# First graph layer: per-slot interleaving of the aggregation and hidden-projection pipeline across the tensor, vector and scalar engines, with changed start and tail

A Trainium2 kernel in raw Bass, reviewed for correctness before it was run.

## The reference

~~~python
import numpy as np
import jax
import jax.numpy as jnp
def _softmax(x, axis=-1):
    return jax.nn.softmax(x, axis=axis)
def _gelu(x):
    return jax.nn.gelu(x, approximate=True)
def _silu(x):
    return jax.nn.silu(x)
def _sigmoid(x):
    return jax.nn.sigmoid(x)
def _layernorm(x, axis=-1, eps=1e-05):
    m = jnp.mean(x, axis=axis, keepdims=True)
    v = jnp.var(x, axis=axis, keepdims=True)
    return (x - m) / jnp.sqrt(v + eps)
def _scatter_add(tgt, idx, src, axis=0):
    return tgt.at[idx].add(src)
def _segment_sum(src, seg, n):
    return jax.ops.segment_sum(src, seg, n)
kernel_name = 'mk_adj_resnorm_d4_adj_r2_0cf339'
def setup_inputs(seed: int=0):
    np.random.seed(seed)
    _w = jnp.asarray
    def _rec_inputs():
        import jax
        import jax.numpy as jnp
        _gk = jax.random.key(seed)
        x = -0.0003929 + 0.9999 * jax.random.normal(jax.random.fold_in(_gk, 1), (32, 256, 128), jnp.float32)
        _a = jax.random.bernoulli(jax.random.fold_in(_gk, 2), 0.0078125, (256, 256))
        _a = jnp.logical_or(_a, jnp.swapaxes(_a, -1, -2))
        _a = jnp.logical_or(_a, jnp.eye(256, dtype=bool))
        _af = _a.astype(jnp.float32)
        _af = _af * jax.random.uniform(jax.random.fold_in(_gk, 3), (256, 256), jnp.float32, 0.05, 1)
        adj = _af
        return (x, adj)
    x, adj = _rec_inputs()
    def _L0_gnn_setup():
        import jax, jax.numpy as jnp
        import numpy as np
        EPS = 1e-05
        def _batchnorm(x, gamma, beta):
            mu = jnp.mean(x, axis=0)
            var = jnp.var(x, axis=0)
            return (x - mu) * jax.lax.rsqrt(var + EPS) * gamma + beta
        key = jax.random.key(seed)
        ks = jax.random.split(key, 4)
        b, n, d, h, o = (32, 1024, 128, 256, 128)
        features = jax.random.normal(ks[0], (b, n, d), dtype=jnp.float32)
        A = jax.random.uniform(ks[1], (n, n), dtype=jnp.float32)
        lim1 = float(np.sqrt(6.0 / (d + h)))
        W1 = jax.random.uniform(ks[2], (h, d), minval=-lim1, maxval=lim1, dtype=jnp.float32)
        b1 = jnp.zeros((h,), jnp.float32)
        lim2 = float(np.sqrt(6.0 / (h + o)))
        W2 = jax.random.uniform(ks[3], (o, h), minval=-lim2, maxval=lim2, dtype=jnp.float32)
        b2 = jnp.zeros((o,), jnp.float32)
        g1 = jnp.ones((h,), jnp.float32)
        be1 = jnp.zeros((h,), jnp.float32)
        g2 = jnp.ones((o,), jnp.float32)
        be2 = jnp.zeros((o,), jnp.float32)
        return {'features': features, 'A': A, 'W1': W1, 'b1': b1, 'g1': g1, 'be1': be1, 'W2': W2, 'b2': b2, 'g2': g2, 'be2': be2}
    _L0_gnn_all = _L0_gnn_setup()
    _L0_gnn_in = {k: v for k, v in _L0_gnn_all.items() if k in ('W1', 'b1', 'g1', 'be1', 'W2', 'b2', 'g2', 'be2')}
    del _L0_gnn_all
    def _L1_gnn_setup():
        import jax, jax.numpy as jnp
        import numpy as np
        BT, N, D, HEADS, E = (512, 64, 128, 4, 256)
        LRELU_SLOPE = 0.2
        EPS = 1e-08
        key = jax.random.key(seed)
        ks = jax.random.split(key, 8)
        d = D
        return {'H': jax.random.normal(ks[0], (BT, N, d), jnp.float32), 'W_lin': jax.random.normal(ks[1], (d, d), jnp.float32) / np.sqrt(d).astype(np.float32), 'W_val': jax.random.normal(ks[2], (d, d), jnp.float32) / np.sqrt(d).astype(np.float32), 'a': jax.random.normal(ks[3], (HEADS, d // HEADS), jnp.float32), 'W_out': jax.random.normal(ks[4], (d, d), jnp.float32) / np.sqrt(d).astype(np.float32), 'A0': jax.random.uniform(ks[5], (N, N), jnp.float32), 'src': jax.random.randint(ks[6], (E,), 0, N, jnp.int32), 'dst': jax.random.randint(ks[7], (E,), 0, N, jnp.int32)}
    _L1_gnn_all = _L1_gnn_setup()
    _L1_gnn_in = {k: v for k, v in _L1_gnn_all.items() if k in ('W_lin', 'W_val', 'a', 'W_out', 'src', 'dst')}
    del _L1_gnn_all
    def _L2_gnn_setup():
        import jax, jax.numpy as jnp
        import numpy as np
        N = 2048
        NFEAT, NHID, NCLASS = (128, 256, 128)
        B = 4
        def _slconv(x, adj, S, W):
            support = jnp.einsum('bnf,fh->bnh', x, W)
            weighting = adj * S
            return jnp.einsum('nm,bmh->bnh', weighting, support)
        key = jax.random.key(seed)
        ks = jax.random.split(key, 6)
        x = jax.random.normal(ks[0], (B, N, NFEAT), dtype=jnp.float32)
        adj = jax.random.uniform(ks[1], (N, N), dtype=jnp.float32)
        S = jnp.ones((N, N), dtype=jnp.float32)
        W1 = jax.random.normal(ks[2], (NFEAT, NHID), dtype=jnp.float32) / np.sqrt(NFEAT)
        W2 = jax.random.normal(ks[3], (NHID, 2 * NHID), dtype=jnp.float32) / np.sqrt(NHID)
        W3 = jax.random.normal(ks[4], (2 * NHID, NCLASS), dtype=jnp.float32) / np.sqrt(2 * NHID)
        return {'x': x, 'adj': adj, 'S': S, 'W1': W1, 'W2': W2, 'W3': W3}
    _L2_gnn_all = _L2_gnn_setup()
    _L2_gnn_in = {k: v for k, v in _L2_gnn_all.items() if k in ('W1', 'W2', 'W3')}
    del _L2_gnn_all
    def _L3_gnn_setup():
        import jax, jax.numpy as jnp
        import numpy as np
        ALPHA = 0.2
        key = jax.random.key(seed)
        k1, k2, k3, k4 = jax.random.split(key, 4)
        B, N, Fin, Fout = (8, 1024, 128, 128)
        h = jax.random.normal(k1, (B, N, Fin), dtype=jnp.float32)
        adj = jax.random.randint(k2, (N, N), 0, 2).astype(jnp.float32)
        adj = jnp.maximum(adj, jnp.eye(N, dtype=jnp.float32))
        def xavier(k, shape, gain=1.414):
            fan_in, fan_out = (shape[0], shape[1])
            a = gain * np.sqrt(6.0 / (fan_in + fan_out))
            return jax.random.uniform(k, shape, dtype=jnp.float32, minval=-a, maxval=a)
        W = xavier(k3, (Fin, Fout))
        a = xavier(k4, (2 * Fout, 1))
        return {'h': h, 'adj_matrix': adj, 'W': W, 'a': a}
    _L3_gnn_all = _L3_gnn_setup()
    _L3_gnn_in = {k: v for k, v in _L3_gnn_all.items() if k in ('W', 'a')}
    del _L3_gnn_all
    return {'x': x, 'adj': adj, 'L0_gnn_W1': _L0_gnn_in['W1'], 'L0_gnn_b1': _L0_gnn_in['b1'], 'L0_gnn_g1': _L0_gnn_in['g1'], 'L0_gnn_be1': _L0_gnn_in['be1'], 'L0_gnn_W2': _L0_gnn_in['W2'], 'L0_gnn_b2': _L0_gnn_in['b2'], 'L0_gnn_g2': _L0_gnn_in['g2'], 'L0_gnn_be2': _L0_gnn_in['be2'], 'L1_gnn_W_lin': _L1_gnn_in['W_lin'], 'L1_gnn_W_val': _L1_gnn_in['W_val'], 'L1_gnn_a': _L1_gnn_in['a'], 'L1_gnn_W_out': _L1_gnn_in['W_out'], 'L1_gnn_src': _L1_gnn_in['src'], 'L1_gnn_dst': _L1_gnn_in['dst'], 'L2_gnn_W1': _L2_gnn_in['W1'], 'L2_gnn_W2': _L2_gnn_in['W2'], 'L2_gnn_W3': _L2_gnn_in['W3'], 'L3_gnn_W': _L3_gnn_in['W'], 'L3_gnn_a': _L3_gnn_in['a']}
def reference(x, adj, L0_gnn_W1, L0_gnn_b1, L0_gnn_g1, L0_gnn_be1, L0_gnn_W2, L0_gnn_b2, L0_gnn_g2, L0_gnn_be2, L1_gnn_W_lin, L1_gnn_W_val, L1_gnn_a, L1_gnn_W_out, L1_gnn_src, L1_gnn_dst, L2_gnn_W1, L2_gnn_W2, L2_gnn_W3, L3_gnn_W, L3_gnn_a):
    import jax
    import jax.numpy as jnp
    def _L0_gnn_ref(features, A, W1, b1, g1, be1, W2, b2, g2, be2):
        import jax, jax.numpy as jnp
        import numpy as np
        EPS = 1e-05
        def _batchnorm(x, gamma, beta):
            mu = jnp.mean(x, axis=0)
            var = jnp.var(x, axis=0)
            return (x - mu) * jax.lax.rsqrt(var + EPS) * gamma + beta
        b, n, d = features.shape
        A_norm = A + jnp.eye(n, dtype=A.dtype)
        deg = jnp.sum(A_norm, axis=0) + jnp.sum(A_norm, axis=1) - jnp.diagonal(A_norm)
        dinv = jax.lax.rsqrt(deg)
        A_hat = A_norm * dinv[:, None] * dinv[None, :]
        agg = jnp.einsum('nm,bmd->bnd', A_hat, features)
        x = agg.reshape(-1, d)
        h = jax.nn.relu(_batchnorm(x @ W1.T + b1, g1, be1))
        out = h @ W2.T + b2
        out = _batchnorm(out, g2, be2)
        return out.reshape(b, n, -1)
    def _L1_gnn_ref(H, W_lin, W_val, a, W_out, A0, src, dst):
        import jax, jax.numpy as jnp
        import numpy as np
        BT, N, D, HEADS, E = (512, 64, 128, 4, 256)
        LRELU_SLOPE = 0.2
        EPS = 1e-08
        bt, n, d = H.shape
        h, dh = a.shape
        Xq = (H @ W_lin.T).reshape(bt, n, h, dh)
        Xv = (H @ W_val.T).reshape(bt, n, h, dh)
        Qs = Xq[:, src]
        Kt = Xq[:, dst]
        e = jnp.einsum('behd,hd->beh', jax.nn.leaky_relu(Qs + Kt, LRELU_SLOPE), a)
        e = e + jnp.log(A0[src, dst] + EPS)[None, :, None]
        e_t = e.transpose(1, 0, 2)
        m = jax.ops.segment_max(e_t, src, num_segments=n)
        ex = jnp.exp(e_t - m[src])
        denom = jax.ops.segment_sum(ex, src, num_segments=n)
        attn = ex / denom[src]
        Vt = Xv[:, dst].transpose(1, 0, 2, 3)
        Y = jax.ops.segment_sum(attn[..., None] * Vt, src, num_segments=n)
        Y = Y.transpose(1, 0, 2, 3).reshape(bt, n, d)
        return Y @ W_out.T
    def _L2_gnn_ref(x, adj, S, W1, W2, W3):
        import jax, jax.numpy as jnp
        import numpy as np
        N = 2048
        NFEAT, NHID, NCLASS = (128, 256, 128)
        B = 4
        def _slconv(x, adj, S, W):
            support = jnp.einsum('bnf,fh->bnh', x, W)
            weighting = adj * S
            return jnp.einsum('nm,bmh->bnh', weighting, support)
        h = jax.nn.relu(_slconv(x, adj, S, W1))
        h = jax.nn.relu(_slconv(h, adj, S, W2))
        return _slconv(h, adj, S, W3)
    def _L3_gnn_ref(h, adj_matrix, W, a):
        import jax, jax.numpy as jnp
        import numpy as np
        ALPHA = 0.2
        Fout = W.shape[1]
        Wh = jnp.einsum('bnf,fo->bno', h, W)
        a1, a2 = (a[:Fout, 0], a[Fout:, 0])
        s1 = Wh @ a1
        s2 = Wh @ a2
        e = s1[:, :, None] + s2[:, None, :]
        e = jnp.where(e >= 0, e, ALPHA * e)
        e = jnp.where(adj_matrix[None] == 0, -jnp.inf, e)
        attention = jax.nn.softmax(e, axis=-1)
        h_prime = jnp.einsum('bij,bjo->bio', attention, Wh)
        return h_prime
    x = _layernorm(x + _L0_gnn_ref(x, adj, L0_gnn_W1, L0_gnn_b1, L0_gnn_g1, L0_gnn_be1, L0_gnn_W2, L0_gnn_b2, L0_gnn_g2, L0_gnn_be2), axis=-1)
    x = _layernorm(x + _L1_gnn_ref(x, L1_gnn_W_lin, L1_gnn_W_val, L1_gnn_a, L1_gnn_W_out, adj, L1_gnn_src, L1_gnn_dst), axis=-1)
    x = _layernorm(x + _L2_gnn_ref(x, adj, adj, L2_gnn_W1, L2_gnn_W2, L2_gnn_W3), axis=-1)
    x = _layernorm(x + _L3_gnn_ref(x, adj, L3_gnn_W, L3_gnn_a), axis=-1)
    return x
_drawn_inputs = setup_inputs
def setup_inputs(seed=0):
    import zlib
    import numpy as np
    out = dict(_drawn_inputs(seed))
    spreads = {'L0_gnn_b1': (0.0, 0.1),
     'L0_gnn_g1': (1.0, 0.2),
     'L0_gnn_be1': (0.0, 0.1),
     'L0_gnn_b2': (0.0, 0.1),
     'L0_gnn_g2': (1.0, 0.2),
     'L0_gnn_be2': (0.0, 0.1)}
    factors = {}
    for name, (base, spread) in spreads.items():
        noise = np.random.default_rng([zlib.crc32(name.encode()), seed]).standard_normal(out[name].shape)
        drawn = base * np.exp(spread * noise) if base else spread * noise
        out[name] = jnp.asarray(drawn.astype(out[name].dtype))
    for name, factor in factors.items():
        out[name] = (out[name] * factor).astype(out[name].dtype)
    return out
~~~

## The kernel before

This version passed the check below.

Parts that the change does not touch are left out, as marked.

~~~python
from contextlib import ExitStack
import concourse.bass as bass
from concourse import mybir
F32 = mybir.dt.float32
F32R = mybir.dt.float32r
I32 = mybir.dt.int32
ALU = mybir.AluOpType
ACT = mybir.ActivationFunctionType
AX_X = mybir.AxisListType.X
P = 128
B, N, D = 32, 256, 128
T = N // P
E = 256
ET = E // P
HEADS = 4
DH = D // HEADS
H0 = 256
H2A, H2B = 256, 512
GA, GB = H2A // P, H2B // P
Q = B // 2
IT = Q // 2
W = 2 * N
BN_EPS = 1e-5
LN_EPS = 1e-5
LOG_EPS = 1e-8
SLOPE = 0.2
BIG = 1e30
def build(nc, x, adj, adj_t, w1_t, w2_t, bn_cols, wv_t, wq_t, a_head, wo_t, src,
          dst, edge_cols, l2w1, l2w2, l2w3, l3w, l3a, l3w_t, out):
    ctx = ExitStack()
    with ctx:
        def sb(name, shape, dt=F32, scope=ctx):
            return scope.enter_context(nc.sbuf_tensor(name, shape, dt))
        def sem(name):
            return ctx.enter_context(nc.semaphore(name))
        def hilo(name, shape, scope=ctx):
            return sb(name + "_hi", shape, F32R, scope), sb(name + "_lo", shape, F32R, scope)
        psum = ctx.enter_context(nc.psum_tensor("psum", [P, 8, 512], F32))
# ... lines 39 to 134 left out
        def ln_stats(dve, y, p, ln):
            wait_apart(dve, dc, ln.added, 2 * p + 2)
            for s in range(2):
                for k in range(4):
                    i = dve.bn_stats(ln.st[:, s, k, :], y(s, k // 2, k % 2))
            i.then_inc(ln.stats, 2)
            wait_apart(dve, dc, ln.stats, 2 * p + 2)
            for s in range(2):
                for k in range(4):
# ... lines 144 to 171 left out
        def ln_scale(act, y, p, s, ln):
# ... lines 173 to 176 left out
            i.then_inc(ln.done, 1)
        def three(pe, o, lhs, rhs, start, stop):
            pe.matmul(o, lhs[0], rhs[0], start=start, stop=False)
            pe.matmul(o, lhs[0], rhs[1], start=False, stop=False)
# ... lines 181 to 268 left out
        SMALL = 4
        HALF = P // 2
        SM_STEPS, SM_EXP, SM_RESULT = 10, 5, 9
        block = ctx.enter_context(nc.Block())
        @block.sync
        def _(sp):
            sp.dma_start(adj_sb, adj.rearrange("(t p) m -> p t m", p=P)).then_inc(s_adj, 16)
            sp.dma_start(adjt_sb, adj_t.rearrange("(t p) m -> p t m", p=P)).then_inc(s_adj, 16)
            def load_x(s, q, to):
                sp.dma_start(xin[:, s, 0, :, :], x_nat[:, 0, bass.ds(2 * q, 2), :]).then_inc(to[s], 16)
                sp.dma_start(xin[:, s, 1, :, :], x_nat[:, 1, bass.ds(2 * q, 2), :]).then_inc(to[s], 16)
            load_x(0, 0, x_in)
            load_x(1, 1, x_in)
# ... lines 282 to 288 left out
            with sp.Fori(1, IT) as p:
                for s in range(2):
                    sp.wait_ge(x0_lo, 2 * p + s - 1)
                    load_x(s, 2 * p + s, x_in)
            sp.wait_ge(x0_lo, Q)
            load_x(0, 0, x_in2)
            load_x(1, 1, x_in2)
# ... lines 296 to 320 left out
        def _(pool):
# ... lines 322 to 333 left out
            pool.iota(iota_row[:], pattern=[[1, N]], base=0, channel_multiplier=0,
                      allow_small_or_imprecise_dtypes=True).then_inc(pz, 1)
            pool.iota(iota_col[:], pattern=[[P, T]], base=0, channel_multiplier=1,
                      allow_small_or_imprecise_dtypes=True).then_inc(pz, 1)
            pool.memset(log_eps[:], LOG_EPS).then_inc(pz, 1)
            pool.memset(mhalf[:], -0.5).then_inc(pz, 1)
# ... lines 340 to 375 left out
            pool.tensor_scalar(mask[:], adj_sb, 0.0, -BIG, ALU.is_equal, ALU.mult)
            pool.tensor_tensor(wgt[1][:], sq[:], wgt[0][:], ALU.subtract).then_inc(wgt_ready, 1)
            pool.wait_ge(sorted_out, 1)
            for t in range(T):
# ... lines 380 to 394 left out
            def split_x1(p, s, first):
# ... lines 396 to 400 left out
                wait_apart(pool, pz, x1_hi, q + 1)
                pool.tensor_tensor(x1s[1][:, s], xn[:, q], x1s[0][:, s], ALU.subtract).then_inc(x1_lo, 1)
            ln_power(pool, 0, ln0)
            for s in range(2):
# ... lines 405 to 412 left out
            def weigh(s, q, first):
                if not first:
                    pool.wait_ge(wv_lo_ok, q - 1)
                v = vall[:, :, bass.ds(2 * q, 2), :].rearrange("p t j (h c) -> p t (j h) c", c=DH)
# ... lines 417 to 421 left out
            def split_x(p, s, first):
                q = 2 * p + s
                pool.wait_ge(ln1.done, q + 1)
                if not first:
                    pool.wait_ge(pt_done, q - 1)
                pool.tensor_copy(xs[0][:, s], xn[:, q]).then_inc(xs_hi, 1)
                wait_apart(pool, pz, xs_hi, q + 1)
                pool.tensor_tensor(xs[1][:, s], xn[:, q], xs[0][:, s], ALU.subtract).then_inc(xs_lo, 1)
            def split_x3(p, first):
                for s in range(2):
                    q = 2 * p + s
                    pool.wait_ge(ln2.done, q + 1)
                    if not first:
                        pool.wait_ge(ax_done, q - 1)
                    pool.tensor_copy(x3_hi[:, s], xn[:, q]).then_inc(x3_hi_ok, 1)
                    wait_apart(pool, pz, x3_hi_ok, q + 1)
                    pool.tensor_tensor(x3_lo[:, s], xn[:, q], x3_hi[:, s], ALU.subtract).then_inc(x3_lo_ok, 1)
            def step(p, two_ahead=True, ahead=True, behind=True, two_behind=True):
                if two_ahead:
                    for s in range(2):
# ... lines 442 to 446 left out
                if behind:
                    split_x3(p - 1, not two_behind)
                if ahead:
                    split_x(p + 1, 0, False)
# ... lines 451 to 455 left out
            for s in range(2):
                weigh(s, s, True)
            for s in range(2):
                weigh(s, 2 + s, False)
            ln_power(pool, 0, ln1)
            for s in range(2):
                split_x(0, s, True)
            step(0, behind=False, two_behind=False)
            step(1, two_behind=False)
            pool.wait_ge(ve_out, Q)
            pool.wait_ge(sm, 2 * SM_STEPS)
            with pool.Fori(2, IT - 2) as p:
                step(p)
            step(IT - 2, two_ahead=False)
            def end_power(s):
                pool.wait_ge(ln0.var, IT + s + 1)
                pool.tensor_tensor(ln0.r[:, s], ln0.v[:, s], mhalf[:, 0:4], ALU.pow).then_inc(ln0.rstd, 1)
            def fin_power(s, j):
                pool.wait_ge(ln1.var, IT + 2 * s + j + 1)
                pool.tensor_tensor(ln1.r[:, s, j::2], ln1.v[:, s, j::2], mhalf[:, 0:2], ALU.pow).then_inc(ln1.rstd, 1)
            ln_power(pool, IT - 2, ln2)
            ln_power(pool, IT - 3, ln3)
            end_power(0)
            end_power(1)
            ln_power(pool, IT - 2, ln3)
            for s in range(2):
                for j in range(2):
                    fin_power(s, j)
        @block.vector
        def _(dve):
            steps = [0]
            def link(ins):
                steps[0] += 1
                ins.then_inc(dc, 1)
                dve.wait_ge(dc, steps[0])
            dve.wait_ge(pz, 4)
            dve.wait_ge(s_adj, 32)
            for t in range(T):
                blk = slice(t * P, (t + 1) * P)
                dve.scalar_tensor_tensor(out=degm[:, t, :], in0=adj_sb[:, t, :], scalar=1.0, in1=adjt_sb[:, t, :],
                                         op0=ALU.mult, op1=ALU.add, accum_out=degc[:, 0, t:t + 1])
                i = dve.scalar_tensor_tensor(out=prod[:, t, blk], in0=adj_sb[:, t, blk], scalar=1.0, in1=ident[:],
                                             op0=ALU.mult, op1=ALU.mult, accum_out=degc[:, 1, t:t + 1])
            link(i)
            dve.tensor_tensor(degc[:, 2, :], degc[:, 0, :], degc[:, 1, :], ALU.subtract).then_inc(deg_ready, 1)
            dve.wait_ge(at_ready, 1)
            for t in range(T):
                blk = slice(t * P, (t + 1) * P)
                i = dve.tensor_tensor(at1[:, t, blk], at1[:, t, blk], ident[:], ALU.add)
            link(i)
            dve.wait_ge(deg_root, 1)
            dve.reciprocal(dinv[:], root[:]).then_inc(dinv_ready, 1)
            dve.wait_ge(dinv_spread, 1)
            for t in range(T):
                i = dve.scalar_tensor_tensor(out=at1[:, t, :], in0=at1[:, t, :], scalar=dinv[:, t:t + 1],
                                             in1=bank(0)[:, 0, 0:N], op0=ALU.mult, op1=ALU.mult)
            link(i)
            link(dve.tensor_copy(a_hat[0][:], at1[:]))
            dve.tensor_tensor(a_hat[1][:], at1[:], a_hat[0][:], ALU.subtract).then_inc(a_hat_ready, 1)
            def x0_low(p):
                for s in range(2):
                    dve.wait_ge(x0_hi, 2 * p + s + 1)
                    dve.tensor_tensor(x0[1][:, s], xin[:, s], x0[0][:, s], ALU.subtract).then_inc(x0_lo, 1)
            def agg_low(p):
                for s in range(2):
                    dve.wait_ge(agg_hi, 2 * p + s + 1)
                    dve.tensor_tensor(aggt[1][:, s, :], bank(s)[:, 0, :], aggt[0][:, s, :], ALU.subtract).then_inc(agg_lo, 1)
            def h_stats(p):
                for s in range(2):
                    q = 2 * p + s
                    wait_apart(dve, dc, h_out, q + 1)
                    for k in range(H0 // P):
                        i = dve.bn_stats(bst1[:, k, q, :], hraw[:, k, q, :])
                    i.then_inc(h_stat, 1)
            x0_low(0)
            dve.wait_ge(s_small, 16 * SMALL)
            link(dve.tensor_copy(w1t[0][:], w1_raw[:]))
            dve.tensor_tensor(w1t[1][:], w1_raw[:], w1t[0][:], ALU.subtract)
            agg_low(0)
            dve.wait_ge(keys_compared, 1)
            dve.tensor_reduce(rank[:], less[:], AX_X, ALU.add).then_inc(ranks_ready, 1)
            x0_low(1)
            with dve.Fori(1, IT - 1) as p:
                agg_low(p)
                x0_low(p + 1)
                h_stats(p - 1)
            agg_low(IT - 1)
            h_stats(IT - 2)
            h_stats(IT - 1)
            dve.wait_ge(h_stat, Q)
            cs = [0]
            def bn_link(ins):
                cs[0] += 1
                ins.then_inc(bn_chain, 1)
                dve.wait_ge(bn_chain, cs[0])
            def coefficients(ks, stats, bias, gamma, beta, turn):
                mean, rstd, scale, shift = (bco[:, c, ks] for c in range(4))
                for n, k in enumerate(range(ks.start, ks.stop)):
                    i = dve.bn_aggr(bagg[:, k, :], stats[n])
                i.then_inc(bn_var, 1)
                dve.wait_ge(bn_var, turn)
                if turn == 2:
                    dve.tensor_scalar(bagg[:, ks, 1], bagg[:, ks, 1], BN_EPS, None, ALU.add).then_inc(bn_eps, 1)
                bn_link(dve.tensor_tensor(mean, bagg[:, ks, 0], bias, ALU.add))
                if turn == 2:
                    dve.tensor_copy(oraw[:, Q - 1, :], bank(1)[:, 0, :]).then_inc(o_out, 1)
                bn_link(dve.tensor_tensor(shift, bias, mean, ALU.subtract))
                dve.wait_ge(bn_root, turn)
                if turn == 1:
                    bn_link(dve.reciprocal(rstd, rstd))
                bn_link(dve.tensor_tensor(scale, rstd, gamma, ALU.mult))
                bn_link(dve.tensor_tensor(shift, shift, scale, ALU.mult))
                return dve.tensor_tensor(shift, shift, beta, ALU.add)
            coefficients(slice(0, 2), [bst1[:, k].rearrange("p q c -> p (q c)") for k in range(2)],
                         bnp[:, 0:2], bnp[:, 2:4], bnp[:, 4:6], 1).then_inc(bn1_ready, 1)
            def o_stats(p, s):
                q = 2 * p + s
                dve.wait_ge(o_done, q + 1)
                dve.bn_stats(bst2[:, q, :], bank(s)[:, 0, :]).then_inc(o_stat, 1)
            def o_copy(p, s):
                q = 2 * p + s
                dve.tensor_copy(oraw[:, q, :], bank(s)[:, 0, :]).then_inc(o_out, 1)
            with dve.Fori(0, IT - 1) as p:
                for s in range(2):
                    o_stats(p, s)
                    o_copy(p, s)
            o_stats(IT - 1, 0)
            o_copy(IT - 1, 0)
# ... lines 584 to 587 left out
            def variance(p, ln, first):
                if not first:
                    wait_apart(dve, dc, ln.done, 2 * p)
                ln_stats(dve, row(p), p, ln)
                ln_var_eps(dve, p, ln)
# ... lines 593 to 595 left out
            def sum0(p):
                for s in range(2):
# ... lines 598 to 600 left out
                    dve.tensor_tensor(xn[:, q], bank(s)[:, 0, :].rearrange("p (t j d) -> p t j d", t=T, j=2),
                                      xin[:, s], ALU.add).then_inc(ln0.added, 1)
            def leaky(p):
                for s in range(2):
# ... lines 605 to 607 left out
            def variance0(p, first):
                if not first:
                    for s in range(2):
                        wait_apart(dve, dc, ln0_done[s], 2 * p)
                ln_stats(dve, row(p), p, ln0)
                ln_var_eps(dve, p, ln0)
            def apply0(p):
                dve.wait_ge(ln0.rstd, p + 1)
                for k in range(4):
                    y = row(p)(0, k // 2, k % 2)
                    i = dve.tensor_scalar(y, y, ln0.ag[:, 0, k, 0:1], ln0.r[:, 0, k:k + 1], ALU.subtract, ALU.mult)
                i.then_inc(ln0_done[0], 2)
            dve.wait_ge(o_done, Q)
# ... lines 621 to 644 left out
            def take_attention(half):
                dve.wait_ge(sm_t2, half + 1)
                sm_link(dve.tensor_copy(attn_t[:, :, half * HALF:(half + 1) * HALF],
                                        bank(6)[:, 0, 0:ET * HALF].rearrange("p (t c) -> p t c", t=ET)))
            def body(p, behind=True):
                variance0(p + 2, False)
                if behind:
# ... lines 652 to 673 left out
            def weighted_low(p, s):
                dve.wait_ge(wv_hi_ok, 2 * p + s + 1)
                dve.tensor_tensor(wv_lo[:, s], wv[:, s], wv_hi[:, s], ALU.subtract).then_inc(wv_lo_ok, 1)
            def both_low(p):
                for s in range(2):
# ... lines 679 to 686 left out
            def pt_low(p, s):
                dve.wait_ge(pt_hi, 2 * p + s + 1)
                dve.tensor_tensor(pt[1][:, s, :], bank(4 + s)[:, 0, :], pt[0][:, s, :], ALU.subtract).then_inc(pt_lo, 1)
            def h1_low(p, s):
                dve.wait_ge(h1_hi, 2 * p + s + 1)
                dve.scalar_tensor_tensor(out=h1[1][:, s].rearrange("p j t f -> p (j t f)"),
                                         in0=bank(2 * s, 2).rearrange("p k c -> p (k c)"), scalar=0.0,
                                         in1=h1[0][:, s].rearrange("p j t f -> p (j t f)"),
                                         op0=ALU.max, op1=ALU.subtract).then_inc(h1_lo, 1)
            def qt_low(p, s):
                dve.wait_ge(qt_hi, 2 * p + s + 1)
                dve.tensor_tensor(qt[1][:, s], bank(2 * s, 2), qt[0][:, s], ALU.subtract).then_inc(qt_lo, 1)
            def s3_low(p, s):
                dve.wait_ge(s3_hi, 2 * p + s + 1)
                dve.tensor_tensor(s3[1][:, s], bank(s)[:, 0, :].rearrange("p (t j d) -> p t j d", t=T, j=2),
                                  s3[0][:, s], ALU.subtract).then_inc(s3_lo, 1)
            def own_scores(p):
                for s in range(2):
                    q = 2 * p + s
                    wait_apart(dve, dc, ln2.done, q + 1)
                    for c in range(2):
                        for k in range(4):
# ... lines 709 to 711 left out
            def scores3(p):
                for s in range(2):
                    wait_apart(dve, dc, s2_done, 2 * p + s + 1)
                    for k in range(4):
                        i = dve.tensor_tensor_reduce(out=soft[:, s, k, :], in0=bank(4 + s)[:, 0, (k % 2) * N:(k % 2 + 1) * N],
# ... lines 717 to 732 left out
            def turned_low(p, slots=(0, 1)):
                for s in slots:
                    dve.wait_ge(ext_hi_ok, 2 * p + s + 1)
                    dve.tensor_tensor(ext_lo[:, s].rearrange("p j t n -> p (j t n)"),
                                      bank(2 * s, 2).rearrange("p k c -> p (k c)"),
                                      ext_hi[:, s].rearrange("p j t n -> p (j t n)"), ALU.subtract).then_inc(ext_lo_ok, 1)
            def weights3(p, first):
                if not first:
# ... lines 741 to 743 left out
            def sum3(p, first):
                dve.wait_ge(r_step, p + 1)
                for s in range(2):
# ... lines 747 to 756 left out
                    i.then_inc(ln3.added, 1)
            def step(p, two_ahead=True, ahead=True, behind=True, two_behind=True, between=None, beside=None):
                for s in range(2):
                    pt_low(p, s)
# ... lines 761 to 817 left out
            L, M, K = IT - 1, IT - 2, IT - 3
# ... lines 819 to 917 left out
            for k in range(4):
                y = xn[:, 2 * M, k // 2, k % 2, :]
                i = dve.tensor_scalar(y, y, ln2.ag[:, 0, k, 0:1], ln2.r[:, 0, k:k + 1], ALU.subtract, ALU.mult)
            i.then_inc(ln2.done, 1)
            qt_low(L, 1)
# ... lines 923 to 949 left out
            s3_low(L, 1)
            slot_scores(L, 0, 0, own_ok)
            end_maxima(0)
            add(L, 1, o2_done, 3, ln2)
            end_norm_stats(1)
            end_highest(0)
            end_leaky(0)
            end_norm(1)
            dve.wait_ge(exr_done, 2 * M + 4)
            slot_scores(L, 1, 1, s12_ok)
            slot_scores(L, 1, 0, own_ok)
            end_maxima(1)
            end_highest(1)
            end_leaky(1)
            dve.wait_ge(r_step, M + 1)
            for s in range(2):
                for j in range(2):
                    end_add(M, s, j, 6 - 2 * s, ri, ln3.added if j else None)
            ln_stats(dve, row(M), M, ln3)
            ln_var_eps(dve, M, ln3)
            def end_weights(s):
                dve.wait_ge(ex_ready, 2 * L + 2 * s + 2)
                dve.reciprocal(ri_last[:, s], rs[:, s]).then_inc(r_step, 1)
                dve.wait_ge(r_step, L + s + 1)
            end_weights(0)
            for j in range(2):
                end_add(L, 0, j, 2, ri_last, ln1.added)
                fin_norm_stats(0, j)
            end_weights(1)
            for j in range(2):
                fin_norm(0, j)
            ln_apply(dve, row(M), lambda t, j: row(M)(0, t, j), M, 0, ln3)
            for j in range(2):
                end_add(L, 1, j, 0, ri_last, ln1.added)
                fin_norm_stats(1, j)
            for j in range(2):
                fin_norm(1, j)
        @block.scalar
        def _(act):
            def x0_high(p):
                for s in range(2):
                    act.wait_ge(x_in[s], 32 * (p + 1))
                    act.activation(x0[0][:, s], xin[:, s], ACT.Copy).then_inc(x0_hi, 1)
            def agg_high(p):
                for s in range(2):
                    act.wait_ge(agg_done, 2 * p + s + 1)
                    act.activation(aggt[0][:, s, :], bank(s)[:, 0, :], ACT.Copy).then_inc(agg_hi, 1)
            def h_raw(p):
                for s in range(2):
                    q = 2 * p + s
                    act.wait_ge(h_done, q + 1)
                    act.activation(hraw[:, :, q, :], bank(2 + 2 * s, 2), ACT.Copy).then_inc(h_out, 1)
            act.wait_ge(s_adj, 32)
            act.activation(at1[:], adjt_sb, ACT.Copy).then_inc(at_ready, 1)
            act.wait_ge(deg_ready, 1)
            act.wait_ge(pz, 9)
            act.activation(root[:], degc[:, 2, :], ACT.Sqrt, bias=ones[:, 0:1]).then_inc(deg_root, 1)
            x0_high(0)
            with act.Fori(0, IT - 1) as p:
                agg_high(p)
                x0_high(p + 1)
                h_raw(p)
            agg_high(IT - 1)
            h_raw(IT - 1)
            act.wait_ge(edges_sorted, 1)
            act.activation(sorted_bc[:], bank(6)[:, 0, :].rearrange("p (a e) -> p a e", a=2), ACT.Copy)
            act.activation(wa[:].rearrange("p k d -> p (k d)"), bank(7)[:, 0, D:3 * D], ACT.Copy)
            act.activation(sorted_col[:], bank(7)[:, 0, 0:ET], ACT.Copy).then_inc(sorted_out, 1)
            def bn_sqrt(ks, turn):
                act.wait_ge(bn_var, turn)
                act.activation(bco[:, 1, ks], bagg[:, ks, 1], ACT.Sqrt, bias=eps[:]).then_inc(bn_root, 1)
            bn_sqrt(slice(0, 2), 1)
            act.wait_ge(bn1_ready, 1)
            with act.Fori(0, Q) as q:
                for k in range(H0 // P):
                    act.activation(hraw[:, k, q, :], hraw[:, k, q, :], ACT.Relu, bias=bco[:, 3, k:k + 1],
                                   scale=bco[:, 2, k:k + 1]).then_inc(relu_ready, 1)
            act.preload_act_table_set("natural_log_exp_and_others")
            act.wait_ge(adj_dst_done, 1)
            act.activation(adj_dst[:], bank(6)[:, 0, :].rearrange("p (t e) -> p t e", t=T), ACT.Copy).then_inc(adj_dst_out, 1)
            act.wait_ge(bn2_ready, 1)
            def bn_out(p, first):
                for s in range(2):
                    q = 2 * p + s
                    if not first:
                        act.wait_ge(t1_done, q - 1)
                    act.activation(bnt[:, s, :], oraw[:, q, :], ACT.Identity, bias=bco[:, 3, 2:3], scale=bco[:, 2, 2:3]).then_inc(bnt_ready, 1)
            def gathered(p):
                for s in range(2):
                    act.wait_ge(g_done, 2 * p + s + 1)
                    act.activation(g1[:, s].rearrange("p j k e -> p j (k e)"), gathered_bank(s), ACT.Copy).then_inc(g_out, 1)
            def projected(p, s):
                q = 2 * p + s
                act.wait_ge(z_done, q + 1)
                act.activation(z1[:, s, :], bank(2 + 2 * s)[:, 0, :], ACT.Copy).then_inc(z_ready, 1)
                act.wait_ge(ve_done, q + 1)
                act.activation(vall[:, :, bass.ds(2 * q, 2), :],
                               bank(3 + 2 * s)[:, 0, :].rearrange("p (t j d) -> p t j d", t=ET, j=2), ACT.Copy).then_inc(ve_out, 1)
            def scale0(p):
                act.wait_ge(ln0.rstd, p + 1)
                for k in range(4):
                    y = row(p)(1, k // 2, k % 2)
                    i = act.activation(y, y, ACT.Identity, bias=ln0.b[:, 1, k:k + 1], scale=ln0.r[:, 1, k:k + 1])
# ... lines 1053 to 1060 left out
            def weighted_high(p, s, first):
                act.wait_ge(wv_ready, 2 * p + s + 1)
                if not first:
                    act.wait_ge(y1_done, 2 * p + s - 1)
                act.activation(wv_hi[:, s], wv[:, s], ACT.Copy).then_inc(wv_hi_ok, 1)
            def y1_turned(p, s, psum_bank):
                act.wait_ge(y1_done, 2 * p + s + 1)
                act.activation(y1t[:, s, :], bank(psum_bank)[:, 0, :], ACT.Copy).then_inc(y1_out, 1)
            scale0(0)
            bn_out(3, False)
            scale0(1)
            with act.Fori(0, IT - 4) as p:
                gathered(p)
                bn_out(p + 4, False)
# ... lines 1075 to 1088 left out
            for s in range(2):
                weighted_high(0, s, True)
            y1_turned(0, 0, 6)
            y1_turned(0, 1, 0)
# ... lines 1093 to 1096 left out
            def pt_high(p, s):
                act.wait_ge(pt_done, 2 * p + s + 1)
                act.activation(pt[0][:, s, :], bank(4 + s)[:, 0, :], ACT.Copy).then_inc(pt_hi, 1)
            def h1_high(p, s):
                act.wait_ge(h1_done, 2 * p + s + 1)
                act.activation(h1[0][:, s].rearrange("p j t f -> p (j t f)"), bank(2 * s, 2).rearrange("p k c -> p (k c)"),
                               ACT.Relu).then_inc(h1_hi, 1)
            def qt_high(p, s):
                act.wait_ge(qt_done, 2 * p + s + 1)
                act.activation(qt[0][:, s], bank(2 * s, 2), ACT.Copy).then_inc(qt_hi, 1)
            def h2_relu(p, s, g):
                act.wait_ge(h2_done, GB * (2 * p + s) + g + 1)
                act.activation(h2[:, s, g, :], bank(4 + g)[:, 0, :], ACT.Relu).then_inc(h2_out, 1)
            def s3_high(p, s):
                act.wait_ge(s3_done, 2 * p + s + 1)
                act.activation(s3[0][:, s], bank(s)[:, 0, :].rearrange("p (t j d) -> p t j d", t=T, j=2),
                               ACT.Copy).then_inc(s3_hi, 1)
            def sum_scores(p):
                for s in range(2):
# ... lines 1116 to 1126 left out
            def turned_exps(p, s):
                act.wait_ge(exr_done, 2 * p + s + 1)
                act.activation(ext_hi[:, s].rearrange("p j t n -> p (j t n)"),
                               bank(2 * s, 2).rearrange("p k c -> p (k c)"), ACT.Copy).then_inc(ext_hi_ok, 1)
            def attended(p, s):
                act.wait_ge(ax_done, 2 * p + s + 1)
                act.activation(axt[:, s, :], bank(2 * s)[:, 0, :], ACT.Copy).then_inc(ax_out, 1)
            def step(p, two_ahead=True, ahead=True, behind=True, two_behind=True):
                for s in range(2):
                    pt_high(p, s)
# ... lines 1137 to 1178 left out
            L, M, K = IT - 1, IT - 2, IT - 3
# ... lines 1180 to 1198 left out
            def end_copied(u, j, base):
                act.wait_ge(exr_done, 2 * M + 2 * u + j + 1)
                if u >= 2:
                    act.wait_ge(ax_done, 2 * M + 2 * (u - 2) + j + 1)
                act.activation(h2[:, u % 2, j, :], bank(base + j)[:, 0, :], ACT.Copy).then_inc(ext_hi_ok, 1)
            def end_attended(u, j, base):
                act.wait_ge(ax_done, 2 * M + 2 * u + j + 1)
                act.activation(axt[:, u % 2, j * N:(j + 1) * N], bank(base + j)[:, 0, 0:N], ACT.Copy).then_inc(ax_out, 1)
            for s in range(2):
                pt_high(L, s)
# ... lines 1209 to 1231 left out
                slot_sums(M, s)
            s3_high(L, 0)
            attended(K, 1)
            relu1(0, 3)
            exps(M, 0)
            relu1(1, 4)
            exps(M, 1)
            s3_high(L, 1)
            for u, base in ((0, 6), (1, 4)):
                for j in range(2):
                    end_copied(u, j, base)
            end_sums(0)
            for j in range(2):
                end_attended(0, j, 6)
            end_exps(0)
            for j in range(2):
                end_attended(1, j, 4)
            for j in range(2):
                end_copied(2, j, 2)
            ln_scale(act, last_sum, K, 0, ln3)
            ln_scale(act, last_sum, K, 1, ln3)
            end_sums(1)
            for j in range(2):
                end_attended(2, j, 2)
            end_exps(1)
            for j in range(2):
                end_copied(3, j, 0)
            for j in range(2):
                end_attended(3, j, 0)
            act.wait_ge(ln3.done, 2 * M + 1)
            ln_scale(act, row(M), M, 1, ln3)
        @block.tensor
        def _(pe):
            pe.wait_ge(pz, 9)
            pe.wait_ge(dinv_ready, 1)
            for t in range(T):
                i = pe.transpose(bank(0)[:, 0, t * P:(t + 1) * P], dinv[:, t:t + 1].broadcast_to([P, P]), ident[:])
            i.then_inc(dinv_spread, 1)
            pe.wait_ge(a_hat_ready, 1)
            def pass1(p, first):
                for s in range(2):
                    pe.wait_ge(x0_lo, 2 * p + s + 1)
                    for j in range(2):
                        for t in range(T):
                            i = three(pe, bank(s)[:, 0, j * N:(j + 1) * N], [h[:, s, t, j, :] for h in x0],
                                      [h[:, t, :] for h in a_hat], t == 0, t == T - 1)
                    i.then_inc(agg_done, 1)
                for s in range(2):
                    q = 2 * p + s
                    pe.wait_ge(agg_lo, q + 1)
                    if not first:
                        pe.wait_ge(h_out, q - 1)
                    for k in range(H0 // P):
                        i = three(pe, bank(2 + 2 * s + k)[:, 0, :], [h[:, k * P:(k + 1) * P] for h in w1t],
                                  [h[:, s, :] for h in aggt], True, True)
                    i.then_inc(h_done, 1)
            pass1(0, True)
            with pe.Fori(1, IT) as p:
                pass1(p, False)
            pe.wait_ge(edges_ranked, 1)
            for k in range(2):
                for t in range(ET):
                    pe.matmul(bank(6)[:, 0, k * E:(k + 1) * E], ecol_bc[:, k, t, :], perm[:, t, :], start=(t == 0), stop=(t == ET - 1))
            pe.wait_ge(s_wts, 16 * 12)
            pe.wait_ge(s_small, 16 * SMALL)
            for k in range(2):
                pe.matmul(bank(7)[:, 0, (k + 1) * D:(k + 2) * D], l3a_s[:, k:k + 1].broadcast_to([P, P]), l3wt_s[:], start=True, stop=True)
            for m in range(ET):
                for t in range(ET):
                    i = pe.matmul(bank(7)[:, 0, m:m + 1], perm[:, t, m * P:(m + 1) * P], ecol_f[:, 0, t:t + 1],
                                  start=(t == 0), stop=(t == ET - 1))
            i.then_inc(edges_sorted, 1)
            def pass2(p, first):
                for s in range(2):
                    q = 2 * p + s
                    if not first:
                        pe.wait_ge(o_out, q - 1)
                    for k in range(H0 // P):
                        pe.wait_ge(relu_ready, 2 * q + k + 1)
                        i = pe.matmul(bank(s)[:, 0, :], w2t[:, k, :], hraw[:, k, q, :], start=(k == 0), stop=(k == 1))
                    i.then_inc(o_done, 1)
            pass2(0, True)
            with pe.Fori(1, IT) as p:
                pass2(p, False)
            pe.wait_ge(sel_ready, 1)
            for n in range(T):
                for t in range(T):
                    i = pe.matmul(bank(6)[:, 0, n * E:(n + 1) * E], adjt_sb[:, t, n * P:(n + 1) * P], sdst[:, t, :],
                                  start=(t == 0), stop=(t == T - 1))
            i.then_inc(adj_dst_done, 1)
            pe.wait_ge(weights_split, 1)
            pe.wait_ge(o_out, Q)
            def turn_out(p, first):
                for s in range(2):
                    q = 2 * p + s
                    pe.wait_ge(bnt_ready, q + 1)
                    if not first:
                        pe.wait_ge(ln0.added, q - 1)
                    for t in range(T):
# ... lines 1331 to 1334 left out
            def gather(p, first):
                for s in range(2):
                    q = 2 * p + s
                    pe.wait_ge(x1_lo, q + 1)
                    if not first:
                        pe.wait_ge(z_ready, q - 1)
                        pe.wait_ge(ve_out, q - 1)
# ... lines 1342 to 1346 left out
            def project(p):
                for s in range(2):
                    pe.wait_ge(g_out, 2 * p + s + 1)
                    pe.matmul(bank(2 + 2 * s)[:, 0, :], wvq[:, 1, :], g1[:, s, :, 0, :], start=True, stop=True).then_inc(z_done, 1)
                    for e in range(ET):
                        for j in range(2):
                            k = 2 * e + j
                            i = pe.matmul(bank(3 + 2 * s)[:, 0, k * D:(k + 1) * D], g1[:, s, j, 1, e * P:(e + 1) * P],
                                          wvq[:, 0, :], start=True, stop=True)
                    i.then_inc(ve_done, 1)
            def score(p):
                for s in range(2):
                    q = 2 * p + s
                    pe.wait_ge(l_ready, q + 1)
                    for e in range(ET):
                        for j in range(2):
                            i = pe.matmul(bank(7)[:, 0, bass.ds(e * P + HEADS * (2 * q + j), HEADS)],
                                          l1[:, s, j * E + e * P:j * E + (e + 1) * P], head_a[:], start=True, stop=True)
                    i.then_inc(e_done, 1)
            turn_out(0, True)
            turn_out(1, False)
            pe.wait_ge(picked, 1)
# ... lines 1369 to 1371 left out
            turn_out(2, False)
            gather(0, True)
            turn_out(3, False)
            project(0)
# ... lines 1376 to 1484 left out
            def output3(p, s):
# ... lines 1486 to 1491 left out
                i.then_inc(o3_done, 1)
            def step(p, first=False, ahead=True, behind=True, two_behind=True, beside=None):
                for s in range(2):
                    if two_behind:
# ... lines 1496 to 1562 left out
            L, M, K = IT - 1, IT - 2, IT - 3
# ... lines 1564 to 1655 left out
def kernel(**inputs):
# ... lines 1657 to 1674 left out
    aps = {k: nc.dram_tensor("in_" + k, v.shape, mybir.dt.from_np(v.dtype), kind="ExternalInput").ap() for k, v in arrays.items()}
    out = nc.dram_tensor("out_x", (B, N, D), F32, kind="ExternalOutput").ap()
# ... lines 1677 to 1680 left out
~~~

## The change

The first pass over the 16 batch pairs used to run in whole trips of two slots: both aggregations, then both hidden projections. It is now software-pipelined per slot, so the tensor engine alternates the projection of pair q with the aggregation of pair q+2 while the scalar and vector engines split the next operands. The first x split moves ahead of the degree normalisation and the sqrt activation table is preloaded. For the last two pairs the batch-norm statistics are read straight from PSUM before the copy to `hraw`, which takes that copy off the path to the statistics.

~~~diff
--- before.py
+++ after.py
@@ -504,45 +504,51 @@
                 i = dve.tensor_tensor(at1[:, t, blk], at1[:, t, blk], ident[:], ALU.add)
             link(i)
             dve.wait_ge(deg_root, 1)
             dve.reciprocal(dinv[:], root[:]).then_inc(dinv_ready, 1)
+            def x0_low(q, s):
+                dve.wait_ge(x0_hi, q + 1)
+                dve.tensor_tensor(x0[1][:, s], xin[:, s], x0[0][:, s], ALU.subtract).then_inc(x0_lo, 1)
+            def agg_low(q, s):
+                dve.wait_ge(agg_hi, q + 1)
+                dve.tensor_tensor(aggt[1][:, s, :], bank(s)[:, 0, :], aggt[0][:, s, :], ALU.subtract).then_inc(agg_lo, 1)
+            def h_stats(q):
+                wait_apart(dve, dc, h_out, q + 1)
+                for k in range(H0 // P):
+                    i = dve.bn_stats(bst1[:, k, q, :], hraw[:, k, q, :])
+                i.then_inc(h_stat, 1)
+            def last_stats(q, s):
+                dve.wait_ge(h_done, q + 1)
+                for k in range(H0 // P):
+                    i = dve.bn_stats(bst1[:, k, q, :], bank(2 + 2 * s + k)[:, 0, :])
+                i.then_inc(h_stat, 1)
+            x0_low(0, 0)
             dve.wait_ge(dinv_spread, 1)
             for t in range(T):
                 i = dve.scalar_tensor_tensor(out=at1[:, t, :], in0=at1[:, t, :], scalar=dinv[:, t:t + 1],
                                              in1=bank(0)[:, 0, 0:N], op0=ALU.mult, op1=ALU.mult)
             link(i)
             link(dve.tensor_copy(a_hat[0][:], at1[:]))
             dve.tensor_tensor(a_hat[1][:], at1[:], a_hat[0][:], ALU.subtract).then_inc(a_hat_ready, 1)
-            def x0_low(p):
-                for s in range(2):
-                    dve.wait_ge(x0_hi, 2 * p + s + 1)
-                    dve.tensor_tensor(x0[1][:, s], xin[:, s], x0[0][:, s], ALU.subtract).then_inc(x0_lo, 1)
-            def agg_low(p):
-                for s in range(2):
-                    dve.wait_ge(agg_hi, 2 * p + s + 1)
-                    dve.tensor_tensor(aggt[1][:, s, :], bank(s)[:, 0, :], aggt[0][:, s, :], ALU.subtract).then_inc(agg_lo, 1)
-            def h_stats(p):
-                for s in range(2):
-                    q = 2 * p + s
-                    wait_apart(dve, dc, h_out, q + 1)
-                    for k in range(H0 // P):
-                        i = dve.bn_stats(bst1[:, k, q, :], hraw[:, k, q, :])
-                    i.then_inc(h_stat, 1)
-            x0_low(0)
+            x0_low(1, 1)
             dve.wait_ge(s_small, 16 * SMALL)
             link(dve.tensor_copy(w1t[0][:], w1_raw[:]))
             dve.tensor_tensor(w1t[1][:], w1_raw[:], w1t[0][:], ALU.subtract)
-            agg_low(0)
+            for s in range(2):
+                agg_low(s, s)
+                x0_low(2 + s, s)
             dve.wait_ge(keys_compared, 1)
             dve.tensor_reduce(rank[:], less[:], AX_X, ALU.add).then_inc(ranks_ready, 1)
-            x0_low(1)
             with dve.Fori(1, IT - 1) as p:
-                agg_low(p)
-                x0_low(p + 1)
-                h_stats(p - 1)
-            agg_low(IT - 1)
-            h_stats(IT - 2)
-            h_stats(IT - 1)
+                for s in range(2):
+                    agg_low(2 * p + s, s)
+                    x0_low(2 * p + 2 + s, s)
+                    h_stats(2 * p - 2 + s)
+            for s in range(2):
+                agg_low(Q - 2 + s, s)
+                h_stats(Q - 4 + s)
+            for s in range(2):
+                last_stats(Q - 2 + s, s)
             dve.wait_ge(h_stat, Q)
             cs = [0]
             def bn_link(ins):
                 cs[0] += 1
@@ -985,33 +991,39 @@
             for j in range(2):
                 fin_norm(1, j)
         @block.scalar
         def _(act):
-            def x0_high(p):
-                for s in range(2):
-                    act.wait_ge(x_in[s], 32 * (p + 1))
-                    act.activation(x0[0][:, s], xin[:, s], ACT.Copy).then_inc(x0_hi, 1)
-            def agg_high(p):
-                for s in range(2):
-                    act.wait_ge(agg_done, 2 * p + s + 1)
-                    act.activation(aggt[0][:, s, :], bank(s)[:, 0, :], ACT.Copy).then_inc(agg_hi, 1)
-            def h_raw(p):
-                for s in range(2):
-                    q = 2 * p + s
-                    act.wait_ge(h_done, q + 1)
-                    act.activation(hraw[:, :, q, :], bank(2 + 2 * s, 2), ACT.Copy).then_inc(h_out, 1)
+            def x0_high(p, s):
+                act.wait_ge(x_in[s], 32 * (p + 1))
+                act.activation(x0[0][:, s], xin[:, s], ACT.Copy).then_inc(x0_hi, 1)
+            def agg_high(q, s):
+                act.wait_ge(agg_done, q + 1)
+                act.activation(aggt[0][:, s, :], bank(s)[:, 0, :], ACT.Copy).then_inc(agg_hi, 1)
+            def h_raw(q, s):
+                act.wait_ge(h_done, q + 1)
+                act.activation(hraw[:, :, q, :], bank(2 + 2 * s, 2), ACT.Copy).then_inc(h_out, 1)
+            act.preload_act_table_set("sqrt_and_others")
             act.wait_ge(s_adj, 32)
             act.activation(at1[:], adjt_sb, ACT.Copy).then_inc(at_ready, 1)
+            x0_high(0, 0)
             act.wait_ge(deg_ready, 1)
             act.wait_ge(pz, 9)
             act.activation(root[:], degc[:, 2, :], ACT.Sqrt, bias=ones[:, 0:1]).then_inc(deg_root, 1)
-            x0_high(0)
-            with act.Fori(0, IT - 1) as p:
-                agg_high(p)
-                x0_high(p + 1)
-                h_raw(p)
-            agg_high(IT - 1)
-            h_raw(IT - 1)
+            x0_high(0, 1)
+            for s in range(2):
+                agg_high(s, s)
+                x0_high(1, s)
+            with act.Fori(1, IT - 1) as p:
+                for s in range(2):
+                    h_raw(2 * p - 2 + s, s)
+                    agg_high(2 * p + s, s)
+                    x0_high(p + 1, s)
+            for s in range(2):
+                h_raw(Q - 4 + s, s)
+                agg_high(Q - 2 + s, s)
+            for s in range(2):
+                act.wait_ge(h_stat, Q - 1 + s)
+                h_raw(Q - 2 + s, s)
             act.wait_ge(edges_sorted, 1)
             act.activation(sorted_bc[:], bank(6)[:, 0, :].rearrange("p (a e) -> p a e", a=2), ACT.Copy)
             act.activation(wa[:].rearrange("p k d -> p (k d)"), bank(7)[:, 0, D:3 * D], ACT.Copy)
             act.activation(sorted_col[:], bank(7)[:, 0, 0:ET], ACT.Copy).then_inc(sorted_out, 1)
@@ -1267,28 +1279,34 @@
             for t in range(T):
                 i = pe.transpose(bank(0)[:, 0, t * P:(t + 1) * P], dinv[:, t:t + 1].broadcast_to([P, P]), ident[:])
             i.then_inc(dinv_spread, 1)
             pe.wait_ge(a_hat_ready, 1)
-            def pass1(p, first):
-                for s in range(2):
-                    pe.wait_ge(x0_lo, 2 * p + s + 1)
-                    for j in range(2):
-                        for t in range(T):
-                            i = three(pe, bank(s)[:, 0, j * N:(j + 1) * N], [h[:, s, t, j, :] for h in x0],
-                                      [h[:, t, :] for h in a_hat], t == 0, t == T - 1)
-                    i.then_inc(agg_done, 1)
-                for s in range(2):
-                    q = 2 * p + s
-                    pe.wait_ge(agg_lo, q + 1)
-                    if not first:
-                        pe.wait_ge(h_out, q - 1)
-                    for k in range(H0 // P):
-                        i = three(pe, bank(2 + 2 * s + k)[:, 0, :], [h[:, k * P:(k + 1) * P] for h in w1t],
-                                  [h[:, s, :] for h in aggt], True, True)
-                    i.then_inc(h_done, 1)
-            pass1(0, True)
-            with pe.Fori(1, IT) as p:
-                pass1(p, False)
+            def aggregate(q, s):
+                pe.wait_ge(x0_lo, q + 1)
+                for j in range(2):
+                    for t in range(T):
+                        i = three(pe, bank(s)[:, 0, j * N:(j + 1) * N], [h[:, s, t, j, :] for h in x0],
+                                  [h[:, t, :] for h in a_hat], t == 0, t == T - 1)
+                i.then_inc(agg_done, 1)
+            def hidden0(q, s, first):
+                pe.wait_ge(agg_lo, q + 1)
+                if not first:
+                    pe.wait_ge(h_out, q - 1)
+                for k in range(H0 // P):
+                    i = three(pe, bank(2 + 2 * s + k)[:, 0, :], [h[:, k * P:(k + 1) * P] for h in w1t],
+                              [h[:, s, :] for h in aggt], True, True)
+                i.then_inc(h_done, 1)
+            for s in range(2):
+                aggregate(s, s)
+            for s in range(2):
+                hidden0(s, s, True)
+                aggregate(2 + s, s)
+            with pe.Fori(2, IT) as p:
+                for s in range(2):
+                    hidden0(2 * p - 2 + s, s, False)
+                    aggregate(2 * p + s, s)
+            for s in range(2):
+                hidden0(Q - 2 + s, s, False)
             pe.wait_ge(edges_ranked, 1)
             for k in range(2):
                 for t in range(ET):
                     pe.matmul(bank(6)[:, 0, k * E:(k + 1) * E], ecol_bc[:, k, t, :], perm[:, t, :], start=(t == 0), stop=(t == ET - 1))
~~~

## The check

The check is the build for the chip, then a run in the instruction-level simulator with its race detector on. The run must end, and the outputs must be finite and agree with the reference within bounds. The ways it can end:

A. it passes
B. a data race: two accesses to the same memory (SBUF, PSUM or DRAM) that nothing orders, a PSUM bank conflict among them
C. a semaphore race: a wait that different increments can meet, or an increment or clear that is not ordered with a wait and can change what the wait sees
D. deadlock or hang: instructions wait on each other for ever, whether the build finds the cycle, the simulator stops, or the run times out
E. NaN or inf turns up in an output or on the way
F. wrong values: finite, but they differ from the reference by more than the check allows
G. a read of memory that was never written or still holds another tile's data, or an access out of bounds
H. the build refuses the kernel: no space, an operand or instruction that the hardware rules do not allow, or a check of the builder such as low-precision accumulation
I. the chip stops the program with an error

## The review, before the run

Constants: Q = 16, IT = 8, slot s = q mod 2.

**Trip counts.**
- PE: aggregates 0, 1; then hidden 0, agg 2, hidden 1, agg 3. `Fori(2, IT)` gives hidden 2..13 and agg 4..15, and the tail gives hidden 14, 15.
- ACT: x0_high 0..3 and agg_high 0, 1 before the loop. `Fori(1, IT - 1)` gives h_raw 0..11, agg_high 2..13 and x0_high 4..15. The tail gives h_raw 12, agg_high 14, h_raw 13, agg_high 15, h_raw 14, 15.
- DVE: x0_low 0..15, agg_low 0..15, h_stats 0..13 and last_stats 14, 15.
- Each of the six counters (`x0_hi`, `x0_lo`, `agg_done`, `agg_hi`, `agg_lo`, `h_done`) ends at 16, in order of q. So do `h_out` and `h_stat`.

**Banks 0 and 1.** `aggregate(q, s)` follows `hidden0(q-2, s)`, whose `pe.wait_ge(agg_lo, q + 1)` proves that DVE has read the bank. DVE had waited for `agg_hi`, so ACT's read is finished too. The first use of bank 0 after the dinv transposes is behind `a_hat_ready`.

**Banks 2 to 5.** `pe.wait_ge(h_out, q - 1)` protects reuse. The new reader is `last_stats`. It waits for `h_done` 15 and reads banks 2, 3 while PE writes 4, 5; PE's write there waited for `h_out` >= 14. ACT waits for `h_stat` >= `Q - 1 + s`, which is 15 then 16. Only `last_stats(14)` and `last_stats(15)` can reach those values, because h_stats supplies exactly 14. The two PSUM readers therefore never share a bank.

**x0 and xin.** x0_high(q) overwrites x0[0] after agg_high(q-2), which waited for `agg_done` >= q-1; PE had waited for `x0_lo` before that. x0_low(q) follows agg_low(q-2), so PE has finished with x0[1]. SP's unchanged `x0_lo >= 2p+s-1` still releases the right xin slot.

**aggt.** agg_high(q) follows h_raw(q-2), which waited for `h_done` >= q-1. agg_low(q) inherits this through `agg_hi`.

**hraw, last two pairs.** This is the least obvious place. DVE no longer waits for `h_out` 15 and 16, yet ACT's Relu loop reads those columns in place. The order survives: h_raw precedes the Sqrt in ACT's queue, the Sqrt raises `bn_root`, DVE waits for it and then raises `bn1_ready`, and ACT waits for that. In-order completion on one engine is already relied on by the passing code, for example the single `sorted_out` increment after three copies.

**Deadlock.** At the start, x0_high(0, 0) needs only SP's unconditional load, and x0_low(0, 0) needs only that. In trip p, h_raw(2p-2+s) needs hidden(2p-2+s), which needs agg_low from the DVE trip before. agg_high(2p+s) needs x0_low(2p+s), also from the trip before. In the tail, hidden 14 needs `h_out` 13 and hidden 15 needs `h_out` 14, and ACT produces both before it blocks on `h_stat`. No cycle.

**w1t.** Still written before the first agg_low, so PE sees it through `agg_lo`.

**Operands.** bn_stats on a 512-wide PSUM bank already appears in `o_stats`. Index `2 * p - 2 + s` starts at 0 for p = 1. `sqrt_and_others` is a named set in the Trainium skill (ScalarE: Activation LUTs), and Copy appears in every set.

**Numerics.** The last statistics read the values that h_raw copies; at most a rounding on the copy differs.

**Least trust.** `x0_high(0, 0)` now runs before `deg_ready` and `pz` >= 9. If x0 shared space with DVE's early scratch `degm` or `prod`, that write would be a race. Allocations are not shown. at1 could not have overlapped x0 in the passing version either.

Chances: A 87%, B 6%, C 1%, D 2%, E 0.5%, F 1%, G 1%, H 1%, I 0.5%.

Forecast: A

## The result

The version passed the check. It also gave the right result on a Trainium2 chip.

## An earlier try

An earlier version of this change failed with a data race:

~~~text
PsumBankConflict: PSUM bank conflict (core 0): Activation READ(psum) and the earlier DVE READ(psum) both use PSUM bank 2, partitions 0-31, and nothing orders them: the earlier instruction is DVE instruction #76 and engine Activation is only synchronized with DVE instructions through #70. Two engines may not access one 2048-byte PSUM bank within the same 32-partition quadrant at the same time, reads included and whether or not their bytes overlap (here partitions 0-127 on DVE and 0-127 on Activation): the bank is one single-ported RAM per partition and the hardware does not arbitrate. On trn2 the NEFF runs to completion and NRT reports TRAINIUM_NC_ERROR_TYPE_PSUM_COLLISION (NRT_EXEC_COMPLETED_WITH_ERR, code 1004), a colliding read can return corrupted data and a colliding Activation or DVE write is mostly dropped; measured for every pairing of a PE write, an Activation read or write and a DVE read or write in one block, clean across quadrants and across banks. Order the two with a semaphore wait, or put them on different banks. (neuron-cc's scheduler fences such pairs, in a pass concourse does not run; Tile serializes the accesses to each PSUM bank.)
[cut]
~~~

From that version to this one:

~~~diff
--- before.py
+++ after.py
@@ -1015,18 +1015,19 @@
             with act.Fori(1, IT - 1) as p:
                 for s in range(2):
                     h_raw(2 * p - 2 + s, s)
                     agg_high(2 * p + s, s)
                     x0_high(p + 1, s)
             for s in range(2):
                 h_raw(Q - 4 + s, s)
                 agg_high(Q - 2 + s, s)
             for s in range(2):
+                act.wait_ge(h_stat, Q - 1 + s)
                 h_raw(Q - 2 + s, s)
             act.wait_ge(edges_sorted, 1)
             act.activation(sorted_bc[:], bank(6)[:, 0, :].rearrange("p (a e) -> p a e", a=2), ACT.Copy)
             act.activation(wa[:].rearrange("p k d -> p (k d)"), bank(7)[:, 0, D:3 * D], ACT.Copy)
             act.activation(sorted_col[:], bank(7)[:, 0, 0:ET], ACT.Copy).then_inc(sorted_out, 1)
             def bn_sqrt(ks, turn):
                 act.wait_ge(bn_var, turn)
                 act.activation(bco[:, 1, ks], bagg[:, ks, 1], ACT.Sqrt, bias=eps[:]).then_inc(bn_root, 1)
             bn_sqrt(slice(0, 2), 1)
~~~

## Which parts matter

Each of these was run through the same check:

- the change without its part at lines 1271 to 1290 (from `def pass1(p, first):`) of the kernel before: passed the check

## Why

**The decisive place: two readers of banks 2 to 5.** `last_stats(q, s)` reads `bank(2 + 2 * s + k)[:, 0, :]` on the vector engine, and `h_raw(q, s)` reads `bank(2 + 2 * s, 2)` on the scalar engine. Both are released by the same event, `h_done` >= q + 1. Before the change only the scalar engine read these banks in this pass, and the statistics came from `hraw` in SBUF.

The earlier try lacked one line and failed with "Activation READ(psum) and the earlier DVE READ(psum) both use PSUM bank 2". In the tail, bank 2 is s = 0, k = 0, so q = 14. Adding `act.wait_ge(h_stat, Q - 1 + s)` is the whole difference from that try to this version. The Trainium skill's PSUM page counts read against read on one bank and quadrant as a collision.

**The wait's value.** `h_stats` covers q = 0 to 13: twelve in the `Fori` and two after it, 14 increments. `last_stats(14)` brings 15 and `last_stats(15)` brings 16. The waits are 15 and 16, so only the matching reader can meet them. A wait of `Q - 2 + s` would be met by `h_stats(13)` for s = 0 and leave the conflict open (not run).

**No cycle from the new wait.** In code order, the scalar engine runs `h_raw(Q - 4 + s, s)` for both slots, then waits on `h_stat`. The vector engine runs `h_stats(12)` and `h_stats(13)`, then `last_stats(14)`. `h_stats(13)` needs `h_out` 14, raised by `h_raw(13)` ahead of the wait. `last_stats(14)` waits only for `h_done` 15, and that projection needs `agg_lo` 15 and `h_out` 13, neither of which depends on the new wait. Had the tail used `h_stats` for q = 14, the vector engine would wait for `h_out` 15 while the scalar engine waited for `h_stat` 15, and neither could move (not run).

**Reused operands.**
- `aggt[0]`: `h_raw(2 * p - 2 + s, s)` stands before `agg_high(2 * p + s, s)`. Its `h_done` wait shows that the projection two pairs back is over. The `agg_done` wait in `agg_high` gives the same order a second time, because `aggregate(q, s)` stands behind `hidden0(q - 2, s)` in the tensor engine's program order.
- `x0[0]`: `x0_high` follows the `agg_high` two pairs back, whose `agg_done` wait covers the matmuls. Those had waited for `x0_lo`, so the vector engine's read is covered too.
- Banks 0 and 1: `aggregate(q, s)` follows `hidden0(q - 2, s)`, whose `agg_lo` wait closes both readers.

**The last columns of `hraw`.** The vector engine no longer waits for `h_out` 15 and 16. The Relu loop that rewrites `hraw` runs on the scalar engine, after the same engine's `h_raw` copies and after `bn1_ready`.

**The tensor-engine part.** The change without its part at lines 1271 to 1290 also passed. The new scalar and vector order therefore passes with the old trip-wise `pass1` as well; the counters of this pass advance in order of q in both.

**Not settled.** No run isolates the early `x0_high(0, 0)`, the moved `x0_low(0, 0)` or the table preload. Nothing shown measures the time gained.

## On a chip

The report on the earlier try names a missing order between the two reads ("nothing orders them"), so it does not depend on when the two engines meet in the simulator; the Trainium skill's PSUM page says that colliding reads can return wrong data even without the error near the edge of the overlap. Here a Trainium2 run also gave the right result, and beyond that the order between the two readers of banks 2 to 5 rests on the `h_stat` wait in the code.

## The review in hindsight

The forecast was right. The step that decided it was: "ACT waits for `h_stat` >= `Q - 1 + s`, which is 15 then 16. Only `last_stats(14)` and `last_stats(15)` can reach those values, because h_stats supplies exactly 14." The earlier try confirms it: without that line the check reports the conflict on bank 2. The review also put the new wait through a deadlock check with the right numbers (`h_out` 13 and 14 before the scalar engine blocks).

The ranking can be questioned, although the allocations are not shown. Least trust went to an overlap of `x0` with early scratch buffers. The place where one line stood between a pass and a failure was the second PSUM reader, which the review closed correctly but did not rank first.

## What to carry to other kernels

When a change makes a second engine read a PSUM bank, treat the two reads as a conflict even though neither writes: a common producer semaphore releases both readers and orders neither. Look for a wait from one reader to the other, and count that its value cannot be reached before the increment of that very read. Then check that the new wait stands after everything the other reader needs from the waiting engine.
